# A change to a kernel

A Trainium2 kernel in raw Bass. Each change is traced through the code before it is run; then its result is given, and at the end why.

## The inputs

From the reference program:

~~~python
kernel_name = 'mk_vit_tower_cls_d1_tok_img256_r4_c111fc'
~~~

The reference program's inputs, by name, type and shape:

~~~text
x: float32 [128, 64, 64, 3]
cls_tok: float32 [1, 1, 64]
L0_tok_fc0_w: float32 [3, 32]
L0_tok_fc0_b: float32 [32]
L0_tok_ln0_g: float32 [32]
L0_tok_ln0_b: float32 [32]
L0_tok_w1r: float32 [4, 32, 32, 12, 12]
L0_tok_w1i: float32 [4, 32, 32, 12, 12]
L0_tok_w2r: float32 [4, 32, 32, 12, 12]
L0_tok_w2i: float32 [4, 32, 32, 12, 12]
L0_tok_conv_w: float32 [4, 32, 32]
L0_tok_conv_b: float32 [4, 32]
L0_tok_ln_g: float32 [4, 32]
L0_tok_ln_b: float32 [4, 32]
L0_tok_fc1_w: float32 [32, 128]
L0_tok_fc1_b: float32 [128]
L0_tok_fc2_w: float32 [128, 64]
L0_tok_fc2_b: float32 [64]
L0_tok_fc3_w: float32 [64, 1]
L0_tok_fc3_b: float32 [1]
L0_attn_W_xproj: float32 [64, 64]
L0_attn_W_xbproj: float32 [16, 64]
L0_attn_W_dt: float32 [64, 16]
L0_attn_b_dt: float32 [64]
L0_attn_A_log: float32 [64, 16]
L0_attn_D_skip: float32 [64]
L0_attn_W_out: float32 [64, 64]
L0_ffn_ln1_w: float32 [64]
L0_ffn_ln2_w: float32 [64]
L0_ffn_wq: float32 [64, 64]
L0_ffn_wk: float32 [32, 64]
L0_ffn_wv: float32 [32, 64]
L0_ffn_wo: float32 [64, 64]
L0_ffn_router_w: float32 [8, 64]
L0_ffn_w1: float32 [8, 170, 64]
L0_ffn_w2: float32 [8, 64, 170]
L0_ffn_w3: float32 [8, 170, 64]
~~~

## The kernel

This version passes the check below. Parts that the changes do not touch are left out, as marked.

~~~python
from collections import namedtuple
from contextlib import ExitStack
import concourse.bass as bass
import numpy as np
from concourse import mybir
F32 = mybir.dt.float32
ACT = mybir.ActivationFunctionType
ALU = mybir.AluOpType
AX = mybir.AxisListType
NI = 128
S = 64
C = 32
LAYERS = 4
NK = 13
NY = 12
T26 = 2 * NK
B24 = 2 * NY
PX = 2048
CH = 512
MODE = 4 * C
EPS = 1e-5
def constants():
    x = np.arange(S)
    ang = 2 * np.pi / S
    bx = np.zeros((S, NK, 2))
    by = np.zeros((S, NY, 2))
    for k in range(NK):
# ... lines 28 to 34 left out
    forward = bx.reshape(S, NK, 2).transpose(0, 2, 1).reshape(S, T26)
# ... lines 36 to 44 left out
    t["center"] = np.eye(C) - 1.0 / C
# ... lines 46 to 69 left out
    t["combine"] = m.reshape(128, 512)
    return {k: v.astype(np.float32) for k, v in t.items()}
def mixing_weights(w1r, w1i, w2r, w2i):
    out = np.zeros((w1r.shape[0], NY, 4, C, NK, C), np.float32)
# ... lines 74 to 77 left out
    return out.reshape(w1r.shape[0], NY, 4 * C, NK * C)
def build_tokenizer(nc, io, place, h0, debug=None):
    pairs = NI // 2
    halves = pairs // 2
    with ExitStack() as ctx:
        def sb(name, shape):
            return ctx.enter_context(nc.sbuf_tensor("sb_" + name, shape, F32))
        def sem(name):
            return ctx.enter_context(nc.semaphore(name))
        table = sb("table", [128, max(p[2] for p in place.values())])
        def const(name):
            r, a, b = place[name]
            return table[0:r, a:b]
        act_d = nc.dram_tensor("act_scratch", (pairs, 128, PX), F32).ap()
        x_d = nc.dram_tensor("spectrum_in", (NI, NY, 4 * C * NK), F32).ap()
# ... lines 93 to 100 left out
        conv_raw = sb("conv_raw", [C, C])
        conv_rep = sb("conv_rep", [C, 128])
        conv_col = sb("conv_col", [128, C])
        conv_block = sb("conv_block", [128, 128])
        bias_raw = sb("bias_raw", [C, 1])
        bias_cols = sb("bias_cols", [C, 128])
        ones = sb("ones", [128, 128])
        gain = sb("gain", [128, 1])
        shift = sb("shift", [128, 1])
# ... lines 110 to 132 left out
        f2_sb = [sb(f"f2_sb{p}", [112, 16 * T26]) for p in range(2)]
        dense1 = [sb(f"dense1_{p}", [128, CH]) for p in range(4)]
        dense2 = [sb(f"dense2_{p}", [128, CH]) for p in range(4)]
        head_rows = [sb(f"head_rows{h}", [128, CH]) for h in range(2)]
        w_raw = [sb(f"w_raw{p}", [128, NK * C]) for p in range(2)]
        w_sum = [sb(f"w_sum{p}", [128, NK]) for p in range(2)]
        w_cen = [sb(f"w_cen{p}", [128, NK * C]) for p in range(2)]
        w_mix = [sb(f"w_mix{p}", [128, NK * MODE]) for p in range(2)]
        x_in = [sb(f"x_in{p}", [NI, NK * MODE]) for p in range(2)]
        x_t = [sb(f"x_t{p}", [128, 4 * NI]) for p in range(2)]
        y_sb = [sb(f"y_sb{p}", [NI, NK * MODE]) for p in range(2)]
        H = [ctx.enter_context(nc.psum_tensor(f"H{j}", [128, CH], F32)) for j in range(4)]
        TC = ctx.enter_context(nc.psum_tensor("TC", [128, CH], F32))
        TP = ctx.enter_context(nc.psum_tensor("TP", [128, CH], F32))
        M = [ctx.enter_context(nc.psum_tensor(f"M{j}", [128, CH], F32)) for j in range(2)]
# ... lines 148 to 153 stand in the diff
        conv_pe = sem("conv_pe")
        ld = [sem(f"pixels_in{p}") for p in range(2)]
        zl = [sem(f"z_loaded{p}") for p in range(2)]
        st_a = [sem(f"act_stored{p}") for p in range(2)]
        st_x = [sem(f"f2_stored{p}") for p in range(2)]
        st_h = [sem(f"head_stored{p}") for p in range(2)]
        a_done = sem("stepA_done")
        v_ready = sem("v_ready")
        h_ready = sem("h_ready")
        sq_ready = sem("sq_ready")
        var_ready = sem("var_ready")
        rstd_ready = sem("rstd_ready")
        unit_ready = sem("unit_ready")
        tc_ready = sem("tc_ready")
        act_ready = sem("act_ready")
# ... lines 169 to 177 left out
        w_in = [sem(f"w_in{p}") for p in range(2)]
# ... lines 179 to 183 left out
        w_mix_s = sem("w_mixed")
# ... lines 185 to 191 left out
        fc2_act = sem("fc2_act")
        fc3_done = sem("fc3_done")
        fold_pe = sem("fold_pe")
        fold_set = sem("fold_set")
        head_ready = sem("head_ready")
        def at_least(eng, s, n):
            if not isinstance(n, int) or n > 0:
                eng.wait_ge(s, n)
        images = io["x"].rearrange("(n i) h w c -> n (i h) (w c)", i=2)
        y_view = y_d.rearrange("(n i) q f -> n q i f", i=2)
        heads = h0.rearrange("n x y -> (n x y)").rearrange("(n h w v f) -> n h v w f", h=2, w=4, v=2, f=CH)
        x_view = x_d.rearrange("(n i) y m -> n i y m", i=2)
        GROUPS = [(0, 4), (4, 4), (8, 4), (12, 1)]
        def sp_load(e, P, p, n, first):
            if first:
# ... lines 207 to 214 stand in the diff
        def sp_store_act(e, P, p, n):
            e.wait_ge(act_ready, 8 * P + 4 * p + 4)
            e.dma_start(act_d[n], act_out[p][:, :]).then_inc(st_a[p], 16)
        def sp_store_spectrum(e, P, p, n):
            e.wait_ge(f2_ready, 2 * P + p + 1)
            for i in range(2):
                e.dma_start(x_d[n * 2 + i].rearrange("y (b m) -> (y b) m", b=4),
                            f2_sb[p][64 * i:64 * i + 48, :]).then_inc(st_x[p], 16)
        def sp_store(e, P, p, n, last):
            if last:
                for half in range(2):
                    e.wait_ge(head_ready, 2 * n + half + 1)
                    for v in range(2):
                        e.dma_start(heads[n][half, v], head_rows[half][v:128:32, :]).then_inc(st_h[half], 16)
                return
            sp_store_act(e, P, p, n)
            sp_store_spectrum(e, P, p, n)
        PAIRS0 = LAYERS * pairs
        HEAD0 = 4 * PAIRS0
        def pe_first(e, P, p, front, back, back2):
            it = 2 * P + p
            g0 = 4 * it
            def images_turned():
# ... lines 238 to 240 left out
                for u in range(2):
                    e.transpose(M[u][0:96, 0:128], image_in[p][:, 96 * u:96 * u + 96],
                                const("ident")).then_inc(a_done, 1)
            def lift(c, q, j):
                at_least(e, unit_ready, c - 3)
                e.matmul(H[j][:, :], image_t[q][:, 128 * (j // 2):128 * (j // 2) + 128],
                         fc0_block[:, 512 * (j % 2):512 * (j % 2) + 512],
                         start=True, stop=True).then_inc(h_ready, 1)
            def to_channels(c, k):
                e.wait_ge(px_ready, c + 1)
                at_least(e, act_ready, c)
                for u in range(4):
                    mm = e.transpose(TC[:, 128 * u:128 * u + 128], act_px[k % 2][:, 128 * u:128 * u + 128],
                                     const("ident"))
                mm.then_inc(tc_ready, 1)
            def forward_x(k, pr):
                if k == 0:
                    at_least(e, gathered, 2 * pr)
                elif k == 2:
# ... lines 260 to 262 left out
                for h in range(2):
                    dst = TP[64 * h:64 * h + 52, :].rearrange("p (c y) -> p y c", y=32)[:, at:at + 16, :]
                    mm = e.matmul(dst, const("f1"), src[:, :, 16 * h:16 * h + 16], start=True, stop=True,
                                  skip_group_check=True)
                mm.then_inc(fx_done, 1)
            def turn(pr):
# ... lines 269 to 272 left out
                for u in range(2):
                    for b in range(4):
                        at = 128 * (4 * u + b)
                        mm = e.transpose(M[u][:, 128 * b:128 * b + 116], spread[0:116, at:at + 128],
                                         const("ident")[0:116, 0:116])
                    mm.then_inc(f1_done, 1)
            def forward_y(pr):
                e.wait_ge(f1_ready, 2 * pr + 2)
                for i in range(2):
                    src = f1_sb[:, :].rearrange("p (c i t) -> p c i t", c=16, i=2)[:, :, i, :]
                    mm = e.matmul(M[1][64 * i:64 * i + 48, 0:16 * T26], const("f2"), src, start=True, stop=True,
# ... lines 284 to 312 left out
        def act_first(e, P, p, front, back, back2):
            it = 2 * P + p
            g0 = 4 * it
            def squares(c, j):
                e.wait_ge(h_ready, c + 1)
                at_least(e, var_ready, c - 1)
                e.activation(square[j % 2][:, :].rearrange("p (y c) -> p y c", c=C + 1)[:, :, 0:C],
                             H[j][:, :].rearrange("p (y c) -> p y c", c=C), ACT.Square,
                             scale=float(C) ** -0.5).then_inc(sq_ready, 1)
            def gather(half, pr):
                e.wait_ge(fx_done, 4 * pr + 2 * half + 2)
                at_least(e, f1_done, 2 * pr)
                e.activation(spread[0:116, :].rearrange("p (c y) -> p c y", c=16)[:, :, 32 * half:32 * half + 32],
                             TP[0:116, :].rearrange("p (c y) -> p c y", c=16), ACT.Copy).then_inc(gathered, 1)
# ... lines 327 to 331 left out
            def spectrum(q, pr, stored):
                e.wait_ge(f2_done, pr + 1)
                at_least(e, st_x[q], stored)
                e.activation(f2_sb[q][:, :], M[1][0:112, 0:16 * T26], ACT.Copy).then_inc(f2_ready, 1)
            def channels_out(c, q, k):
                e.wait_ge(tc_ready, c + 1)
                if k == 0:
                    at_least(e, st_a[q], 16 * (P if p else P - 1))
# ... lines 340 to 368 left out
        def dve_first(e, P, p, front, back, back2):
# ... lines 370 to 375 left out
            def normal(c, k):
# ... lines 377 to 379 left out
                e.tensor_tensor(rows, H[k][:, :].rearrange("p (y c) -> p y c", c=C),
                                rstd[k][:, :].unsqueeze(2).to_broadcast([128, 16, C]), ALU.mult).then_inc(unit_ready, 1)
                e.wait_ge(unit_ready, c + 1)
                e.tensor_tensor(rows, rows, gain_row[:, :].unsqueeze(1).to_broadcast([128, 16, C]),
# ... lines 384 to 386 left out
                e.tensor_tensor(act_px[k % 2][:, :].rearrange("p (y c) -> p y c", c=C), rows,
                                shift_row[:, :].unsqueeze(1).to_broadcast([128, 16, C]), ALU.add).then_inc(px_ready, 1)
# ... lines 389 to 404 left out
        def pe_mid(e, P, p, front, back, back2, layer):
            it = 2 * P + p
            g0 = 4 * it
            def inverse_x(u):
                if u == 0:
                    e.wait_ge(zl[p], 32 * (P - halves + 1))
# ... lines 411 to 413 left out
                gb = const("gb").rearrange("q (h t n) -> q t h n", h=2, t=2)
# ... lines 415 to 420 left out
            def conv(j):
# ... lines 422 to 425 left out
                for u in range(4):
                    b = 4 * j + u
                    e.matmul(H[j][:, 128 * u:128 * u + 128], act_in[p][:, 128 * b:128 * b + 128],
                             conv_block[:, :], start=(u == 0), stop=False, skip_group_check=True)
            def inverse_y(j):
# ... lines 431 to 433 left out
                e.matmul(H[j][:, :], const("ga")[at:at + 52, :], v_sb[at:at + 52, CH * (j // 2):CH * (j // 2) + CH],
                         start=False, stop=True, skip_group_check=True).then_inc(h_ready, 1)
            def to_channels(c, q, k):
                e.wait_ge(px_ready, c + 1)
                at_least(e, act_ready, c)
                for u in range(4):
                    mm = e.transpose(TC[:, 128 * u:128 * u + 128], act_px[k % 2][:, 128 * u:128 * u + 128],
                                     const("ident"))
                mm.then_inc(tc_ready, 1)
            def forward_x(k, pr):
                if k == 0:
                    at_least(e, gathered, 2 * pr)
                elif k == 2:
# ... lines 447 to 449 left out
                for h in range(2):
                    dst = TP[64 * h:64 * h + 52, :].rearrange("p (c y) -> p y c", y=32)[:, at:at + 16, :]
                    mm = e.matmul(dst, const("f1"), src[:, :, 16 * h:16 * h + 16], start=True, stop=True,
                                  skip_group_check=True)
                mm.then_inc(fx_done, 1)
            def turn(pr):
# ... lines 456 to 459 left out
                for u in range(2):
                    for b in range(4):
                        at = 128 * (4 * u + b)
                        mm = e.transpose(M[u][:, 128 * b:128 * b + 116], spread[0:116, at:at + 128],
                                         const("ident")[0:116, 0:116])
                    mm.then_inc(f1_done, 1)
            def forward_y(pr):
                e.wait_ge(f1_ready, 2 * pr + 2)
                for i in range(2):
                    src = f1_sb[:, :].rearrange("p (c i t) -> p c i t", c=16, i=2)[:, :, i, :]
                    mm = e.matmul(M[1][64 * i:64 * i + 48, 0:16 * T26], const("f2"), src, start=True, stop=True,
# ... lines 471 to 506 left out
        def act_mid(e, P, p, front, back, back2):
# ... lines 508 to 510 left out
            def squares(j):
                e.wait_ge(h_ready, g0 + j + 1)
                at_least(e, var_ready, g0 + j - 1)
                e.activation(square[j % 2][:, :].rearrange("p (y c) -> p y c", c=C + 1)[:, :, 0:C],
                             H[j][:, :].rearrange("p (y c) -> p y c", c=C), ACT.Square,
# ... lines 516 to 520 left out
            def gather(half, pr):
                e.wait_ge(fx_done, 4 * pr + 2 * half + 2)
                at_least(e, f1_done, 2 * pr)
                e.activation(spread[0:116, :].rearrange("p (c y) -> p c y", c=16)[:, :, 32 * half:32 * half + 32],
                             TP[0:116, :].rearrange("p (c y) -> p c y", c=16), ACT.Copy).then_inc(gathered, 1)
# ... lines 526 to 530 left out
            def spectrum(q, pr, stored):
                e.wait_ge(f2_done, pr + 1)
                at_least(e, st_x[q], stored)
                e.activation(f2_sb[q][:, :], M[1][0:112, 0:16 * T26], ACT.Copy).then_inc(f2_ready, 1)
            def channels_out(c, q, k):
                e.wait_ge(tc_ready, c + 1)
                if k == 0:
                    at_least(e, st_a[q], 16 * (P if p else P - 1))
# ... lines 539 to 577 left out
        def dve_mid(e, P, p, front, back, back2):
# ... lines 579 to 584 left out
            def normal(c, k):
# ... lines 586 to 588 left out
                e.tensor_tensor(rows, H[k][:, :].rearrange("p (y c) -> p y c", c=C),
                                rstd[k][:, :].unsqueeze(2).to_broadcast([128, 16, C]), ALU.mult).then_inc(unit_ready, 1)
                e.wait_ge(unit_ready, c + 1)
                e.tensor_tensor(rows, rows, gain_row[:, :].unsqueeze(1).to_broadcast([128, 16, C]),
                                ALU.mult).then_inc(scaled, 1)
                e.wait_ge(scaled, c + 1)
                e.tensor_tensor(rows, rows, shift_row[:, :].unsqueeze(1).to_broadcast([128, 16, C]),
# ... lines 596 to 607 left out
        FC1 = (M[0], M[1], TP, H[3])
        def pe_last(e, P, p, front, back, back2, layer):
# ... lines 610 to 612 left out
            def inverse_x(u):
                if u == 0:
                    e.wait_ge(zl[p], 32 * (P - halves + 1))
# ... lines 616 to 618 left out
                gb = const("gb").rearrange("q (h t n) -> q t h n", h=2, t=2)
                for g in range(4):
                    z = z_in[p][:, 52 * (4 * u + g):52 * (4 * u + g) + 52]
                    for t in range(2):
                        mm = e.matmul(H[2][64 * t:64 * t + 52, 128 * g:128 * g + 128], z, gb[:, t], start=True,
                                      stop=True, skip_group_check=True)
                mm.then_inc(a_done, 1)
            def conv(j):
# ... lines 627 to 630 left out
                for u in range(4):
                    b = 4 * j + u
                    e.matmul(H[j % 2][:, 128 * u:128 * u + 128], act_in[p][:, 128 * b:128 * b + 128],
                             conv_block[:, :], start=(u == 0), stop=False, skip_group_check=True)
            def inverse_y(j):
# ... lines 636 to 638 left out
                e.matmul(H[j % 2][:, :], const("ga")[at:at + 52, :], v_sb[at:at + 52, CH * (j // 2):CH * (j // 2) + CH],
                         start=False, stop=True, skip_group_check=True).then_inc(h_ready, 1)
            def to_channels(c, k):
                e.wait_ge(unit_ready, c + 1)
                at_least(e, act_ready, c)
                for u in range(4):
                    mm = e.transpose(TC[:, 128 * u:128 * u + 128], unit[k % 2][:, 128 * u:128 * u + 128],
                                     const("ident"))
# ... lines 647 to 661 left out
            def dense3_of(c):
                e.wait_ge(fc2_act, 2 * (c - HEAD0) + 2)
                for w in range(4):
                    mm = e.matmul(H[2][32 * w:32 * w + 32, :], fc3_pad[:, :], dense2[w][:, :],
# ... lines 666 to 714 left out
        def act_last(e, P, p, front, back, back2):
            it = 2 * P + p
            g0 = 4 * it
            def intermediate(u):
                e.wait_ge(a_done, 2 * it + u + 1)
                v = v_sb[:, :].rearrange("r (y g c) -> r g y c", g=8, c=4)[:, 4 * u:4 * u + 4]
                e.activation(v, H[2][0:116, :].rearrange("r (g y c) -> r g y c", g=4, c=4),
                             ACT.Copy).then_inc(v_ready, 1)
            def squares(j):
                e.wait_ge(h_ready, g0 + j + 1)
                at_least(e, var_ready, g0 + j - 1)
                e.activation(square[j % 2][:, :].rearrange("p (y c) -> p y c", c=C + 1)[:, :, 0:C],
                             H[j % 2][:, :].rearrange("p (y c) -> p y c", c=C), ACT.Square,
# ... lines 728 to 761 left out
        def dve_last(e, P, p, front, back, back2):
# ... lines 763 to 769 left out
            def normal(c, k):
                e.wait_ge(rstd_ready, c + 1)
                at_least(e, tc_ready, c - 1)
                e.tensor_tensor(unit[k % 2][:, :].rearrange("p (y c) -> p y c", c=C),
                                H[k % 2][:, :].rearrange("p (y c) -> p y c", c=C),
                                rstd[k][:, :].unsqueeze(2).to_broadcast([128, 16, C]), ALU.mult).then_inc(unit_ready, 1)
# ... lines 776 to 778 left out
            def copy_heads(half, ago):
                e.wait_ge(fc3_done, 2 * (local - ago) + half + 1)
                at_least(e, st_h[half], 32 * (local - ago))
                e.tensor_scalar(head_rows[half][:, :], H[2][:, :], fc3_bias[:, 0:1], None,
# ... lines 783 to 811 left out
                e.tensor_tensor(rstd[j][:, :], var[j][:, :], minus_half[:, :], ALU.pow).then_inc(rstd_ready, 1)
        def since(eng, s, before, n):
            if not isinstance(n, int) or n > 0:
                eng.wait_ge(s, before + n)
        def sp_mix_load(e, m, p, layer):
            q, ky = 2 * m + p, 2 * m + p
            if not (isinstance(m, int) and m == 0):
                since(e, w_cen_s, NY * layer, q - 1)
                e.dma_start(w_raw[p][:, :], io["w_mix"][layer, ky]).then_inc(w_in[p], 16)
            since(e, xt_pe, 4 * NY * layer, 4 * (q - 1))
            e.dma_start(x_in[p][:, :], x_d[:, ky, :]).then_inc(x_inq[p], 16)
        def sp_mix_store(e, m, p, layer):
            ky = 2 * m + p
            e.wait_ge(y_s, 4 * NY * layer + 4 * ky + 4)
            e.dma_start(y_d.rearrange("n (y q) f -> n y q f", q=8)[:, ky], y_sb[p][:, :].rearrange("n (q f) -> n q f", q=8)).then_inc(y_out[p], 16)
# ... lines 827 to 836 stand in the diff
            zero = isinstance(m, int) and q == 0
            e.wait_ge(x_inq[p], 16 * (NY // 2 * layer + m + 1))
            xv = x_in[p][:, :].rearrange("n (m k) -> n m k", k=NK)
            def turn(s):
                k0, n = GROUPS[s]
                since(e, xt_s, 4 * q0, 4 * q + s - 1)
                for k in range(k0, k0 + n):
# ... lines 844 to 849 stand in the diff
                    turn(s + 1)
                e.wait_ge(xt_s, 4 * (q0 + q) + s + 1)
                e.wait_ge(w_mix_s, 4 * (q0 + q) + 4)
                since(e, y_s, 4 * q0, 4 * q + s - 1)
                for k in range(k0, k0 + n):
                    dc = zero and k == 0
                    mm = e.matmul(H[2 + s % 2][0:NI, 128 * (k - k0):128 * (k - k0) + 128],
                                  x_t[s % 2][:, NI * (k - k0):NI * (k - k0) + NI],
                                  w_mix[p][:, 128 * k:128 * k + 128], start=True, stop=not dc, skip_group_check=True)
                    if dc:
                        mm = e.matmul(H[2][0:NI, 0:2 * C], bias_cols[:, 0:NI], const("center_dc"),
                                      start=False, stop=True, skip_group_check=True)
                mm.then_inc(y_pe, 1)
                if more and s == 1:
                    pe_combine(e, m + p, 1 - p, layer)
        def act_mix(e, m, p, layer):
            q, q0 = 2 * m + p, NY * layer
            def turned(s):
                n = GROUPS[s][1]
                e.wait_ge(xt_pe, 4 * (q0 + q) + s + 1)
                since(e, y_pe, 4 * q0, 4 * q + s - 1)
                e.activation(x_t[s % 2][:, 0:NI * n], H[s % 2][:, 0:NI * n], ACT.Copy).then_inc(xt_s, 1)
            turned(0)
            for s, (k0, n) in enumerate(GROUPS):
                if s < 3:
                    turned(s + 1)
                e.wait_ge(y_pe, 4 * (q0 + q) + s + 1)
                if s == 0:
                    since(e, y_out[p], 16 * (NY // 2) * layer, 16 * m)
                e.activation(y_sb[p][:, :].rearrange("n (q k a) -> n k q a", k=NK, a=2)[:, k0:k0 + n],
                             H[2 + s % 2][0:NI, 0:128 * n].rearrange("n (k q a) -> n k q a", k=n, a=2),
                             ACT.Copy).then_inc(y_s, 1)
        def dve_center(e, m, p, layer):
            q, q0 = 2 * m + p, NY * layer
            e.wait_ge(w_in[p], 16 * (NY // 2 * layer + m + 1))
            raw = w_raw[p][:, :].rearrange("r (k o) -> r k o", o=C)
            e.tensor_reduce(w_sum[p][:, :], raw, AX.X, ALU.add).then_inc(w_sum_s, 1)
            e.wait_ge(w_sum_s, q0 + q + 1)
            since(e, combined, 4 * q0, 4 * (q - 1))
            e.scalar_tensor_tensor(out=w_cen[p][:, :].rearrange("r (k o) -> r k o", o=C),
                                   in0=w_sum[p][:, :].unsqueeze(2).to_broadcast([128, NK, C]), scalar=-1.0 / C,
# ... lines 891 to 930 stand in the diff
                step(m, 0, True, m > 0, m > 0)
                step(m, 1, True, True, m > 0)
            with fori(2, halves) as m:
                step(m, 0, True, True, True)
                step(m, 1, True, True, True)
            step(halves, 0, False, True, True)
            step(halves, 1, False, False, True)
        def whole_pass(fori, start, step):
            step(start, 0, True, False, False)
            step(start, 1, True, True, False)
            with fori(1, halves) as m:
                step(start + m, 0, True, True, True)
                step(start + m, 1, True, True, True)
            step(start + halves, 0, False, True, True)
        def last_pass(fori, step):
            start = LAYERS * halves
            step(start, 0, True, False, False)
            step(start, 1, True, True, False)
            with fori(1, halves) as m:
                step(start + m, 0, True, True, True)
                step(start + m, 1, True, True, True)
            step(start + halves, 0, False, True, True)
        block = ctx.enter_context(nc.Block())
        @block.sync
        def _(e):
            fori = e.Fori
            e.dma_start(table[:, :], io["tables"]).then_inc(table_in, 16)
            e.dma_start(fc0_rows[0:3, :], io["fc0_w"]).then_inc(param_in, 16)
            e.dma_start(fc0_rows[3:4, :], io["fc0_b"].unsqueeze(0)).then_inc(param_in, 16)
            e.wait_ge(set_up, 5)
            for g in range(4):
                e.dma_start(fc1_rep[32 * g:32 * g + 32, :], io["fc1_w"]).then_inc(param_in, 16)
            e.dma_start(fc1_bias[:, :], io["fc1_b"].unsqueeze(1)).then_inc(param_in, 16)
            e.dma_start(fc2_w[:, :], io["fc2_w"]).then_inc(param_in, 16)
            for g in range(2):
# ... lines 966 to 973 stand in the diff
                        sp_load(e, 0, p, p, True)
                    sp_load(e, 1, 0, 2, True)
                    with fori(0, halves - 2) as m:
                        sp_store_act(e, m, 0, 2 * m)
                        sp_load(e, m + 1, 1, 2 * m + 3, True)
                        sp_store_spectrum(e, m, 0, 2 * m)
                        sp_store_act(e, m, 1, 2 * m + 1)
                        sp_load(e, m + 2, 0, 2 * m + 4, True)
                        sp_store_spectrum(e, m, 1, 2 * m + 1)
                    sp_store_act(e, halves - 2, 0, 2 * halves - 4)
                    sp_load(e, halves - 1, 1, 2 * halves - 1, True)
                    sp_store_spectrum(e, halves - 2, 0, 2 * halves - 4)
# ... lines 986 to 992 stand in the diff
                for p in range(2):
                    sp_store(e, base + halves - 1, p, 2 * (halves - 1) + p, last)
            def sp_step(first, last, base, m):
                for p in range(2):
# ... lines 997 to 1004 stand in the diff
                        sp_mix_store(e, m, p, layer)
                for p in range(2):
# ... lines 1007 to 1019 stand in the diff
            layer_body(LAYERS - 1, True)
            for p in range(2):
                e.wait_ge(st_h[p], 32 * pairs)
        @block.tensor
        def _(e):
            fori = e.Fori
            e.wait_ge(table_in, 16)
            e.wait_ge(set_up, 5)
            for bank in (*M, TP):
                e.matmul(bank[:, :], zeros[:, 0:128], zeros[:, :], start=True, stop=True)
            e.matmul(TP[0:97, 0:C], const("rinp"), fc0_center[:, :], start=True, stop=True).then_inc(prep_pe, 1)
# ... lines 1031 to 1047 stand in the diff
                    for p in range(2):
                        pe_mix(e, m, p, layer, True)
                for p in range(2):
                    pe_mix(e, NY // 2 - 1, p, layer, p == 0)
                if last:
                    last_pass(fori, lambda *at: pe_last(e, *at, layer))
                else:
                    whole_pass(fori, halves * (layer + 1), lambda *at: pe_mid(e, *at, layer))
            with fori(0, LAYERS - 1) as layer:
                body(layer, False)
            body(LAYERS - 1, True)
        @block.scalar
# ... lines 1060 to 1066 stand in the diff
                for p in range(2):
                    act_mix(e, 0, p, layer)
# ... lines 1069 to 1077 stand in the diff
                    whole_pass(fori, halves * (layer + 1), lambda *at: act_mid(e, *at))
            with fori(0, LAYERS - 1) as layer:
                body(layer, False)
            body(LAYERS - 1, True)
        @block.vector
        def _(e):
            fori = e.Fori
            e.memset(fc3_pad[:, :], 0.0).then_inc(set_up, 1)
            e.memset(image_t[0][96:97, :], 1.0)
            e.memset(image_t[1][96:97, :], 1.0).then_inc(set_up, 1)
            e.memset(zeros[:, :], 0.0)
            for p in range(2):
                e.memset(square[p][:, :].rearrange("p (y c) -> p y c", c=C + 1)[:, :, C:C + 1], EPS)
            e.memset(ones[:, :], 1.0).then_inc(set_up, 1)
            e.memset(minus_half[:, :], -0.5)
            e.wait_ge(param_in, 32)
            e.tensor_reduce(fc0_mean[:, :], fc0_rows[:, :], AX.X, ALU.add).then_inc(set_up, 1)
            e.wait_ge(set_up, 4)
            e.scalar_tensor_tensor(out=fc0_center[:, :], in0=fc0_mean[:, 0:1].to_broadcast([4, C]), scalar=-1.0 / C,
                                   in1=fc0_rows[:, :], op0=ALU.mult, op1=ALU.add).then_inc(set_up, 1)
            e.wait_ge(prep_pe, 1)
            e.tensor_copy(fc0_rep[:, :], TP[0:97, 0:C]).then_inc(set_up, 1)
            e.wait_ge(set_up, 6)
# ... lines 1101 to 1112 stand in the diff
                def two_ky(m, more):
                    dve_center(e, m, 1, layer)
                    dve_mix(e, m, 0, layer)
# ... lines 1116 to 1126 stand in the diff
                    whole_pass(fori, halves * (layer + 1), lambda *at: dve_mid(e, *at))
            with fori(0, LAYERS - 1) as layer:
                body(layer, False)
            body(LAYERS - 1, True)
        @block.gpsimd
        def _(e):
            fori = e.Fori
            e.wait_ge(set_up, 7)
            step = lambda P, p, front, *at: pool_step(e, P, p, front)
            first_pass(fori, step)
            with fori(0, LAYERS - 1) as layer:
                whole_pass(fori, halves * (layer + 1), step)
            last_pass(fori, step)
T = S + 1
D = S
NS = 16
# ... lines 1143 to 1232 left out
def build_block(nc, io, tplace, wplace, eplace, h0, out):
    groups = NI // GI
    with ExitStack() as ctx:
        def sb(name, shape):
            return ctx.enter_context(nc.sbuf_tensor("blk_" + name, shape, F32))
        def sem(name):
            return ctx.enter_context(nc.semaphore("b_" + name))
# ... lines 1240 to 1242 left out
        def const(name):
            r, a, b = tplace[name]
            return tables[0:r, a:b]
# ... lines 1246 to 1331 left out
        def wait(e, name, g, c=None):
            e.wait_ge(sig[name], PER[name] * g + (PER[name] if c is None else c))
# ... lines 1334 to 1355 left out
        def active(w):
            return (True, True, True) if not isinstance(w, int) else \
# ... lines 1358 to 1368 left out
        def _(e):
            e.dma_start(tables[:, :], io["block_tables"]).then_inc(loaded, 16)
            e.dma_start(weights[:, :], io["block_weights"]).then_inc(loaded, 16)
# ... lines 1372 to 1385 left out
            def window(w, scan, attn, moe, *after):
                gs, gx = w + 1, w - 1
                old = moe and not (isinstance(gx, int) and gx == 0)
                if old and not scan:
                    store(gx - 1)
                if scan:
# ... lines 1392 to 1404 left out
                    if isinstance(gs, int) and gs == 0:
                        e.dma_start(experts[:, :], io["expert_weights"]).then_inc(experts_in, 16)
                    if old:
                        e.wait_ge(stored, 16 * gx)
                    if not isinstance(gs, int) or gs < groups - 1:
# ... lines 1410 to 1416 left out
        def _(e):
# ... lines 1418 to 1420 left out
            e.matmul(B[2][:, 0:128], wt("wq"), const("rot"), start=True, stop=True)
            e.matmul(B[3][:, 0:128], wt("wk"), const("rot"), start=True, stop=True).then_inc(prep_pe, 1)
            e.wait_ge(prep, 12)
            def mean_of(bank, src):
                return e.matmul(B[bank][:, 0:TOK], const("mean"), src[:, :], start=True, stop=True)
# ... lines 1426 to 1432 left out
            def expert_slot(g, n):
                x, k = n // PARTS, n % PARTS
                if n == 0:
                    e.wait_ge(experts_in, 16)
                    wait(e, "residual", g)
                    e.matmul(B[4][:, 0:TOK], const("ident"), res[:, :], start=True, stop=False, skip_group_check=True)
# ... lines 1439 to 1457 left out
            def features_turned(g):
                wait(e, "feat", g)
                for q in range(Q):
                    mm = e.transpose(B[4][0:T, 128 * q:128 * q + 128], feat[:, T * q:T * q + T], const("ident"))
                mm.then_inc(sig["feat_turned"], 1)
            def scan_slot(g, n, attn):
                if n == SKIP_AT:
                    if attn is not None:
# ... lines 1466 to 1468 left out
                    e.matmul(B[7][:, 0:TOK], const("ident"), h_in[:, :], start=False, stop=False,
# ... lines 1470 to 1477 left out
            def attention_slot(g, n):
# ... lines 1479 to 1488 left out
                if TURN_AT <= n <= TURN_AT + GI:
                    m = n - TURN_AT
                    if m < GI:
# ... lines 1492 to 1495 left out
                        for h in range(NH):
                            mm = e.transpose(B[5][0:T, T * h:T * h + T],
                                             sc[:, T * (NH * m + h):T * (NH * m + h) + T], const("ident")[0:T, 0:T])
# ... lines 1499 to 1538 left out
            def window(w, scan, attn, moe, scan1, attn1, moe1):
                gs, ga, gx = w + 1, w, w - 1
                old = moe and not (isinstance(gx, int) and gx == 0)
# ... lines 1542 to 1566 left out
                if moe:
                    wait(e, "gate", gx)
                    for q in range(Q):
                        mm = e.transpose(B[3][0:2 * NE, T * q:T * q + T], lg[5][:, 2 * NE * q:2 * NE * (q + 1)],
                                         const("ident")[0:T, 0:T])
# ... lines 1572 to 1596 left out
        def _(e):
# ... lines 1598 to 1622 left out
            def window(w, scan, attn, moe, scan1, attn1, moe1):
                gs, ga, gx = w + 1, w, w - 1
                old = moe and not (isinstance(gx, int) and gx == 0)
# ... lines 1626 to 1709 left out
        def _(e):
# ... lines 1711 to 1714 left out
            for h in range(NH):
                e.tensor_scalar(wo_head[h][:, :], wt("wo"), const("head")[:, h:h + 1], None, ALU.mult).then_inc(prep, 1)
            e.wait_ge(prep_act, 1)
            e.tensor_scalar(neg_a[:, :], neg_a[:, :], -1.0, None, ALU.mult).then_inc(prep, 1)
            for x in range(NE):
                cp = e.tensor_copy(pick[:, 128 * x:128 * x + 128].rearrange("p (i d) -> p i d", i=2),
                                   const("ident")[0:2 * NE, 0:2 * NE].rearrange("p (i e) -> p i e", i=2)[:, :, x:x + 1]
                                   .to_broadcast([2 * NE, 2, D]))
            cp.then_inc(prep, 1)
            e.tensor_copy(by_token(h_in[:, :])[:, :, 0:1], wt("cls").unsqueeze(1).to_broadcast([128, Q, 1]))\
# ... lines 1725 to 1727 left out
            def over(ap):
                return ap.unsqueeze(2).to_broadcast([T, GI, NE])
# ... lines 1730 to 1755 left out
            def rope(g, k, dst):
                cos = const("cos").unsqueeze(1).to_broadcast([128, Q, T])
                sin = const("sin").unsqueeze(1).to_broadcast([128, Q, T])
# ... lines 1759 to 1765 left out
            def scan_slot(g, n, attn):
                if n in DRIVE_AT:
# ... lines 1768 to 1772 left out
                    e.tensor_tensor(rows, rows, du[:, :].unsqueeze(1).to_broadcast([128, NC, TOK]),
# ... lines 1774 to 1788 left out
                if n == H1_AT:
                    if attn is not None:
# ... lines 1791 to 1793 left out
            def attention_slot(g, n):
# ... lines 1795 to 1798 left out
                if n == 0:
                    for i in range(2):
                        e.tensor_scalar(q_image[i][:, :], qf[:, :], const("image")[:, i:i + 1], None, ALU.mult)\
                            .then_inc(sig["q_image"], 1)
                if n in KEYS_AT:
                    q = KEYS_AT.index(n)
                    wait(e, "rope", g)
                    e.tensor_tensor(kx[:, NH * T * q:NH * T * (q + 1)].rearrange("p (h t) -> p h t", t=T),
                                    kf[:, T * q:T * q + T].unsqueeze(1).to_broadcast([128, NH, T]),
                                    const("heads").unsqueeze(2).to_broadcast([128, NH, T]), ALU.mult)\
                        .then_inc(sig["kx"], 1)
                if MASK_AT <= n < MASK_AT + GI:
                    m = n - MASK_AT
                    wait(e, "scores", g, m + 1)
                    e.tensor_tensor(rows_v[:, NH * m:NH * m + NH, :],
                                    B[5 + m % 2][0:T, 0:NH * T].rearrange("t (h s) -> t h s", s=T),
                                    const("causal").unsqueeze(1).to_broadcast([T, NH, T]), ALU.add)\
                        .then_inc(sig["masked"], 1)
                if n in SHIFT_AT:
# ... lines 1818 to 1822 left out
                    e.tensor_tensor(rows_h, rows_h, peak_h.unsqueeze(2).to_broadcast([T, Q * NH, T]), ALU.subtract)\
# ... lines 1824 to 1832 left out
                if n in WEIGHT_AT:
# ... lines 1834 to 1836 left out
                    e.tensor_tensor(rows_h, rows_h, rc_h.unsqueeze(2).to_broadcast([T, Q * NH, T]), ALU.mult)\
# ... lines 1838 to 1853 left out
            def gate_steps(g):
# ... lines 1855 to 1859 left out
                order = const("order").unsqueeze(1).to_broadcast([T, GI, NE])
# ... lines 1861 to 1876 left out
                def first():
# ... lines 1878 to 1889 left out
                return shifted, probabilities, first, second
            def window(w, scan, attn, moe, scan1, attn1, moe1):
                gs, ga, gx = w + 1, w, w - 1
                shifted, probabilities, first, second = gate_steps(gx)
# ... lines 1894 to 1923 left out
                if moe:
                    probabilities()
                    first()
# ... lines 1927 to 1949 left out
        def _(e):
            def window(w, scan, attn, moe, *after):
# ... lines 1952 to 1963 left out
                def driven(k):
                    e.wait_ge(bb_in[k], 32 * (gs + 1))
                    rows = wide(rows_bb, k).rearrange("p (n t) -> p n t", t=TOK)
                    e.tensor_tensor(rows, rows, dub[:, :].unsqueeze(1).to_broadcast([128, NC, TOK]),
# ... lines 1968 to 1981 left out
_TOKENIZER = ['x', 'fc0_w', 'fc0_b', 'ln0_g', 'ln0_b', 'conv_w', 'conv_b', 'ln_g', 'ln_b', 'fc1_w', 'fc1_b',
              'fc2_w', 'fc2_b', 'fc3_w', 'fc3_b']
_OUTS = [((NI, T, D), 'float32')]
def build(nc, io, out, place, block_place, weight_place, expert_place):
    h0 = nc.dram_tensor("tokens", (NI, S, S), F32).ap()
    build_tokenizer(nc, io, place, h0)
    build_block(nc, io, block_place, weight_place, expert_place, h0, out)
def kernel(**inputs):
# ... lines 1990 to 1996 left out
    laid["w_mix"] = mixing_weights(*(a['L0_tok_' + name] for name in ('w1r', 'w1i', 'w2r', 'w2i')))
# ... lines 1998 to 2001 left out
    arrays, io = {}, {}
    for name, v in laid.items():
        v = _np.ascontiguousarray(v)
        arrays[f"in_{name}_dram"] = v
        io[name] = nc.dram_tensor(f"in_{name}_dram", v.shape, _mybir.dt.from_np(v.dtype), kind="ExternalInput").ap()
    outs = [nc.dram_tensor(f"out_{i}_dram", shape, _mybir.dt.from_np(_np.dtype(dtype)), kind="ExternalOutput").ap()
            for i, (shape, dtype) in enumerate(_OUTS)]
    build(nc, io, outs[0], place, block_place, weight_place, expert_place)
    r = _run(nc, [arrays], core_ids=[0])
    return r.results[0]["out_0_dram"]
~~~

## The check

Each version is built for the chip and then run in the instruction-level simulator with its race detector on. The run must end, and the outputs must be finite and agree with the reference within bounds. A version can fail by a data race, a semaphore race, a deadlock, NaN or inf, wrong values, a read of memory that it has not written, or a refusal by the build. The simulator fills memory that was never written with NaN and refuses most reads of bytes that still belong to an earlier tile.

## Change 1, to the kernel above

~~~diff
--- before.py
+++ after.py
@@ -148,6 +148,7 @@
         table_in = sem("table_in")
         param_in = sem("param_in")
         layer_in = sem("layer_in")
+        conv_in = sem("conv_in")
         set_up = sem("set_up")
         prep_pe = sem("prep_pe")
         conv_set = sem("conv_set")
@@ -207,8 +208,12 @@
                 at_least(e, a_done, 4 * P + 2 * p - 2)
                 e.dma_start(image_in[p][:, :], images[n]).then_inc(ld[p], 16)
                 return
+            sp_load_act(e, P, p, n)
+            sp_load_spectrum(e, p, n)
+        def sp_load_act(e, P, p, n):
             at_least(e, h_ready, 8 * P + 4 * p - 4)
             e.dma_start(act_in[p][:, :], act_d[n]).then_inc(ld[p], 16)
+        def sp_load_spectrum(e, p, n):
             for i in range(2):
                 e.dma_start(z_in[p][:, :].rearrange("q (g i m) -> q i g m", g=8, i=2)[:, i],
                             y_d[n * 2 + i].rearrange("q (g m) -> q g m", g=8)).then_inc(zl[p], 16)
@@ -827,10 +832,11 @@
         COMBINED = (TC, TP, M[0], M[1])
         def pe_combine(e, m, p, layer):
             q, q0 = 2 * m + p, NY * layer
+            banks = H if isinstance(m, int) and q == 0 else COMBINED
             e.wait_ge(w_cen_s, q0 + q + 1)
             for s in range(4):
                 since(e, w_mix_s, 4 * q0, 4 * (q - 1) + s + 1)
-                e.matmul(COMBINED[s][:, 0:NK * C], const("combine")[:, 128 * s:128 * s + 128], w_cen[p][:, :],
+                e.matmul(banks[s][:, 0:NK * C], const("combine")[:, 128 * s:128 * s + 128], w_cen[p][:, :],
                          start=True, stop=True).then_inc(combined, 1)
         def pe_mix(e, m, p, layer, more):
             q, q0 = 2 * m + p, NY * layer
@@ -844,6 +850,8 @@
                     mm = e.transpose(H[s % 2][:, NI * (k - k0):NI * (k - k0) + NI], xv[:, :, k],
                                      const("ident")[0:NI, 0:NI])
                 mm.then_inc(xt_pe, 1)
+            if zero:
+                e.wait_ge(w_mix_s, 4 * q0 + 4)
             turn(0)
             for s, (k0, n) in enumerate(GROUPS):
                 if s < 3:
@@ -891,40 +899,36 @@
                                    in1=raw, op0=ALU.mult, op1=ALU.add).then_inc(w_cen_s, 1)
         def dve_mix(e, m, p, layer):
             q, q0 = 2 * m + p, NY * layer
+            banks = H if isinstance(m, int) and q == 0 else COMBINED
             since(e, y_pe, 4 * q0, 4 * (q - 1))
             for s in range(4):
                 e.wait_ge(combined, 4 * (q0 + q) + s + 1)
                 a, b = s // 2, s % 2
                 e.tensor_copy(w_mix[p][:, :].rearrange("r (k b c g a) -> r k b g c a", k=NK, b=2, c=4, g=8)[:, :, b, :, :, a],
-                              COMBINED[s][:, 0:NK * C].rearrange("r (k g c) -> r k g c", g=8, c=4)).then_inc(w_mix_s, 1)
-        def sp_layer(e, n, layer, norm):
-            if layer is not None:
-                e.dma_start(conv_raw[:, :], io["conv_w"][layer]).then_inc(layer_in, 16)
-                e.dma_start(bias_raw[:, :], io["conv_b"][layer].unsqueeze(1)).then_inc(layer_in, 16)
+                              banks[s][:, 0:NK * C].rearrange("r (k g c) -> r k g c", g=8, c=4)).then_inc(w_mix_s, 1)
+        def sp_rows(e, norm):
             g, b = norm
-            for u in range(4):
-                if layer is not None and u < 2:
-                    e.wait_ge(st_a[u], 16 * halves * (layer + 1))
-                elif layer is not None:
-                    e.wait_ge(st_x[u - 2], 32 * halves * (layer + 1))
-                e.dma_start(gain[32 * u:32 * u + 32, :], g.unsqueeze(1)).then_inc(layer_in, 16)
-                e.dma_start(shift[32 * u:32 * u + 32, :], b.unsqueeze(1)).then_inc(layer_in, 16)
             e.dma_start(gain_row[:, :], g.partition_broadcast(128)).then_inc(layer_in, 16)
             e.dma_start(shift_row[:, :], b.partition_broadcast(128)).then_inc(layer_in, 16)
+        def sp_conv(e, layer):
+            e.dma_start(conv_raw[:, :], io["conv_w"][layer]).then_inc(conv_in, 16)
+            e.dma_start(bias_raw[:, :], io["conv_b"][layer].unsqueeze(1)).then_inc(conv_in, 16)
+            for p in range(2):
+                e.dma_start(w_raw[p][:, :], io["w_mix"][layer, p]).then_inc(w_in[p], 16)
         def dve_layer(e, n):
-            e.wait_ge(layer_in, 160 + 192 * (n + 1))
+            e.wait_ge(conv_in, 32 * (n + 1))
             e.tensor_copy(conv_rep[:, :].rearrange("o (g c) -> o g c", g=4),
                           conv_raw[:, :].unsqueeze(1).to_broadcast([C, 4, C])).then_inc(conv_set, 1)
             e.tensor_scalar(bias_cols[:, :], ones[0:C, :], bias_raw[:, 0:1], None, ALU.mult).then_inc(conv_set, 1)
             e.wait_ge(conv_pe, n + 1)
-            e.tensor_copy(conv_col[:, :], TP[:, 0:C]).then_inc(conv_set, 1)
+            e.tensor_copy(conv_col[:, :], H[0][:, 0:C]).then_inc(conv_set, 1)
             e.wait_ge(conv_set, 4 * n + 3)
             e.tensor_tensor(conv_block[:, :].rearrange("p (g o) -> p g o", g=4),
                             const("maskc").rearrange("p (g o) -> p g o", g=4),
                             conv_col[:, :].unsqueeze(1).to_broadcast([128, 4, C]), ALU.mult).then_inc(conv_set, 1)
         def pe_layer(e, n):
             e.wait_ge(conv_set, 4 * n + 2)
-            e.matmul(TP[:, 0:C], conv_rep[:, :], const("center"), start=True, stop=True).then_inc(conv_pe, 1)
+            e.matmul(H[0][:, 0:C], conv_rep[:, :], const("center"), start=True, stop=True).then_inc(conv_pe, 1)
             e.wait_ge(conv_set, 4 * n + 4)
         def first_pass(fori, step):
             for m in range(2):
@@ -966,8 +970,12 @@
                 e.dma_start(fc2_bias[64 * g:64 * g + 64, :], io["fc2_b"].unsqueeze(1)).then_inc(param_in, 16)
                 e.dma_start(fc3_pad[64 * g:64 * g + 64, g:g + 1], io["fc3_w"]).then_inc(param_in, 16)
             e.dma_start(fc3_bias[:, :], io["fc3_b"].partition_broadcast(128)).then_inc(param_in, 16)
-            sp_layer(e, 0, None, (io["ln0_g"], io["ln0_b"]))
-            def one_pass(first, last, start):
+            for u in range(4):
+                e.dma_start(gain[32 * u:32 * u + 32, :], io["ln_g"][LAYERS - 1].unsqueeze(1)).then_inc(param_in, 16)
+                e.dma_start(shift[32 * u:32 * u + 32, :], io["ln_b"][LAYERS - 1].unsqueeze(1)).then_inc(param_in, 16)
+            sp_rows(e, (io["ln0_g"], io["ln0_b"]))
+            sp_conv(e, 0)
+            def one_pass(first, last, start, layer=None):
                 base = start
                 if first:
                     for p in range(2):
@@ -986,7 +994,9 @@
                     sp_store(e, halves - 2, 1, 2 * halves - 3, False)
                 else:
                     for p in range(2):
-                        sp_load(e, base, p, p, False)
+                        sp_load_spectrum(e, p, p)
+                    if not last:
+                        sp_conv(e, layer + 1)
                     if halves > 1:
                         with fori(0, halves - 1) as m:
                             sp_step(first, last, base, m)
@@ -997,8 +1007,6 @@
                     sp_load(e, base + m + 1, p, 2 * (m + 1) + p, first)
                     sp_store(e, base + m, p, 2 * m + p, last)
             def mix(layer):
-                for p in range(2):
-                    sp_mix_load(e, 0, p, layer)
                 with fori(0, NY // 2 - 1) as m:
                     for p in range(2):
                         sp_mix_load(e, m + 1, p, layer)
@@ -1007,13 +1015,18 @@
                     sp_mix_store(e, NY // 2 - 1, p, layer)
             def layer_body(layer, last):
                 for p in range(2):
-                    e.dma_start(w_raw[p][:, :], io["w_mix"][layer, p]).then_inc(w_in[p], 16)
+                    e.wait_ge(st_x[p], 32 * halves * (layer + 1))
+                for p in range(2):
+                    sp_mix_load(e, 0, p, layer)
                 e.wait_ge(act_ready, 8 * halves * (layer + 1))
-                sp_layer(e, layer + 1, layer, (io["ln_g"][layer], io["ln_b"][layer]))
+                sp_rows(e, (io["ln_g"][layer], io["ln_b"][layer]))
+                for p in range(2):
+                    e.wait_ge(st_a[p], 16 * halves * (layer + 1))
+                    sp_load_act(e, halves * (layer + 1), p, p)
                 mix(layer)
                 for p in range(2):
                     e.wait_ge(y_out[p], 16 * (NY // 2) * (layer + 1))
-                one_pass(False, last, halves * (layer + 1))
+                one_pass(False, last, halves * (layer + 1), layer)
             one_pass(True, False, 0)
             with fori(0, LAYERS - 1) as layer:
                 layer_body(layer, False)
@@ -1031,17 +1044,15 @@
             e.wait_ge(set_up, 7)
             first_pass(fori, lambda *at: pe_first(e, *at))
             def body(layer, last):
-                e.wait_ge(h_ready, 8 * halves * (layer + 1))
                 e.wait_ge(unit_ready, 8 * halves * (layer + 1))
+                pe_layer(e, layer)
+                pe_combine(e, 0, 0, layer)
                 e.wait_ge(act_ready, 8 * halves * (layer + 1))
                 e.wait_ge(f2_ready, 2 * halves * (layer + 1))
-                pe_layer(e, layer)
                 if last:
-                    e.wait_ge(param_in, 16 * 13)
-                    e.wait_ge(layer_in, 160 + 192 * LAYERS)
+                    e.wait_ge(param_in, 16 * 21)
                     e.matmul(TC[:, 0:1], fc1_rep[0:C, :], shift[0:C, 0:1], start=True, stop=True).then_inc(fold_pe, 1)
                     e.wait_ge(fold_set, 2)
-                pe_combine(e, 0, 0, layer)
                 for p in range(2):
                     pe_mix(e, 0, p, layer, True)
                 with fori(1, NY // 2 - 1) as m:
@@ -1060,7 +1071,6 @@
         def _(e):
             fori = e.Fori
             e.preload_act_table_set("gelu_and_others")
-            e.wait_ge(layer_in, 160)
             e.wait_ge(set_up, 3)
             first_pass(fori, lambda *at: act_first(e, *at))
             def body(layer, last):
@@ -1069,9 +1079,8 @@
                 with fori(1, NY // 2) as m:
                     for p in range(2):
                         act_mix(e, m, p, layer)
-                e.wait_ge(layer_in, 160 + 192 * (layer + 1))
                 if last:
-                    e.wait_ge(param_in, 16 * 13)
+                    e.wait_ge(param_in, 16 * 21)
                     e.wait_ge(fold_set, 2)
                     last_pass(fori, lambda *at: act_last(e, *at))
                 else:
@@ -1101,12 +1110,13 @@
             e.tensor_tensor(fc0_block[:, :].rearrange("p (y c) -> p y c", c=C),
                             const("maski").unsqueeze(2).to_broadcast([97, 32, C]),
                             fc0_rep[:, :].unsqueeze(1).to_broadcast([97, 32, C]), ALU.mult).then_inc(set_up, 1)
-            e.wait_ge(layer_in, 160)
+            e.wait_ge(layer_in, 32)
             first_pass(fori, lambda *at: dve_first(e, *at))
             def body(layer, last):
                 dve_layer(e, layer)
+                dve_center(e, 0, 0, layer)
                 if last:
-                    e.wait_ge(param_in, 16 * 13)
+                    e.wait_ge(param_in, 16 * 21)
                     e.tensor_scalar(fc1_scaled[:, :], fc1_rep[:, :], gain[:, 0:1], None, ALU.mult).then_inc(fold_set, 1)
                     e.wait_ge(fold_pe, 1)
                     e.tensor_tensor(fc1_shifted[:, :], TC[:, 0:1], fc1_bias[:, :], ALU.add).then_inc(fold_set, 1)
@@ -1116,11 +1126,11 @@
                     if more:
                         dve_center(e, m + 1, 0, layer)
                     dve_mix(e, m, 1, layer)
-                dve_center(e, 0, 0, layer)
                 two_ky(0, True)
                 with fori(1, NY // 2 - 1) as m:
                     two_ky(m, True)
                 two_ky(NY // 2 - 1, False)
+                e.wait_ge(layer_in, 32 * (layer + 2))
                 if last:
                     last_pass(fori, lambda *at: dve_last(e, *at))
                 else:
~~~

### Trace

1. The diff in order.
 - Semaphore `conv_in` is added.
 - `sp_load` splits into `sp_load_act` (`act_in`, `ld`) and `sp_load_spectrum` (`z_in`, `zl`).
 - `pe_combine` and `dve_mix` use the `H` banks for q=0.
 - `pe_mix` gains a wait on `w_mix_s` for q=0.
 - `sp_layer` becomes `sp_rows` (`layer_in`, 2 DMAs) and `sp_conv` (`conv_in`, 2 DMAs, plus `w_raw`/`w_in`).
 - The conv product moves from `TP` to `H[0]`.
 - `gain`/`shift` load once on `param_in`.
 - `one_pass`, `mix` and `layer_body` are reordered on SP.
 - The PE body puts `pe_layer` and `pe_combine` before the `act_ready`/`f2_ready` waits and drops the `h_ready` wait.
 - The scalar `layer_in` waits go. The vector `layer_in` wait moves after the mix, and `dve_center(0,0)` moves up.

2. `param_in` count. fc0 gives 2, fc1_rep 4, fc1_bias 1, fc2_w 1, the g loop 4 and fc3_bias 1, which is 13. The u loop adds 8, giving 21, and all three waits say 16 * 21. The early `wait_ge(param_in, 32)` on vector could be met by later DMAs only if they were issued before it. SP holds them behind `set_up` 5, which vector increments after that wait. The count closes.

3. Does anything in early passes need the old per-layer `gain`/`shift`? Printed first and mid `normal` use `gain_row` and `shift_row` on vector. Only the fold reads `gain[:, 0:1]` and `shift[0:C, 0:1]`, in the last layer. The last pass used `ln_g[layer]` with layer=3, and the single load takes `LAYERS - 1`, also 3. The middle of the scalar `channels_out` is left out, but its input already carries gain and shift. The values stay the same.

4. `layer_in` now adds 32 initially and 32 per layer. Vector waits for 32, then 32*(layer+2): 64 for layer 0 and 160 for layer 3. `sp_rows` in layer L follows `act_ready` 8*halves*(L+1). That chain runs `px_ready`, `tc_ready`, `act_ready`, so vector's reads of the rows are finished and its previous `layer_in` wait has passed. There is neither a WAR hazard nor an ambiguous wait.

5. `conv_in`: `sp_conv(0)` gives 32, and `dve_layer(n)` waits 32*(n+1). `sp_conv(layer+1)` runs inside `one_pass` when not last, so layers 1, 2 and 3 are loaded. Could it overwrite `conv_raw`, `bias_raw` or `w_raw` while vector reads them? It follows both `y_out` waits at 96*(layer+1). Those follow all `y_s`, hence all `y_pe`, hence `w_mix_s` for q=11. Vector has by then done `dve_layer` and every center. The overwrite is ordered.

6. `w_in[p]`: one load from `sp_conv` and five from `sp_mix_load(m+1)`, so 6 per layer. Center q waits 16*(6*layer+m+1): 16 at m=0 of layer 0, 96 at m=5, 112 at layer 1. The q=2 load waits `w_cen_s` ≥ 12*layer+1, so center q=0 has read `w_raw[0]` and passed its wait. `sp_mix_load(e, 0, ...)` has integer m 0 and skips `w_raw`, so nothing is loaded twice.

7. x loads: `layer_body` waits `st_x[p]` 32*halves*(layer+1) for both p, two DMAs per pair and halves pairs per p. All of `x_d` has landed. The old readers of `x_in` finished before the previous layer's `y_out` wait. `x_inq` still gets 6 per layer.

8. Early act loads: each waits `st_a[p]` 16*halves*(layer+1), so `act_d[0]` and `act_d[1]` are complete. The `h_ready` bound is 8P-4 for p=0 and 8P for p=1, with P=halves*(layer+1). Both are reached by the preceding pass, which SP's `act_ready` wait already implies. `ld[p]` receives the same halves increments per pass, since `one_pass` now issues only the spectrum for the first pairs. Could it meet an earlier pixel wait? All those waits preceded `act_ready`. This closes too.

9. `z_in` first loads: `sp_load_spectrum` has no `h_ready` wait of its own. In `sp_load` it follows `sp_load_act`'s 8P+4p-4 bound. In `one_pass` it follows the `y_out` waits, which come after all previous-pass PE work. Data in `y_d` and freedom of `z_in` both hold.

10. `H[0]` for conv: PE waits `unit_ready` 8*halves*(layer+1). The instruction that increments `unit_ready` is vector's read of `H[k]`. It depends on `rstd_ready`, behind `var_ready` and scalar's `squares`. Thus both readers are off all four banks, and dropping `h_ready`, PE's own signal, loses nothing. Vector copies `H[0]` after `conv_pe`, and PE waits `conv_set` 4n+4 before combining into `H[0]`. Scalar touches `H` next only after `xt_pe`. No bank collision appears here.

11. `conv_block` is overwritten after `conv_pe`. PE's earlier reads precede that matmul, and the Trainium skill's TensorE page says matmuls complete in program order.

12. q=0 combine: `w_cen_s` 12*layer+1 comes from the moved `dve_center`, ahead of the fold. `since` arguments are -3, -2, -1, 0, all skipped. Each bank uses 416 of 512 columns. Vector's `dve_mix(0,0)` has m=0 as an integer and reads `H` too. For q=1, reached through `pe_combine(m+p=0, 1)`, both sides choose `COMBINED`; in loops m is symbolic and both choose `COMBINED`. Banks match.

13. Is `H` reused too soon? `turn(0)` writes `H[0]`, but `if zero` waits `w_mix_s` 4*q0+4, which is all four q=0 copies. y outputs into `H[2]` and `H[3]` come later. For q=1, TC, TP and M are written after `act_ready` and `f2_ready`; `gathered` and f1 reads precede `f2_ready`. Those reads are finished.

14. Is there a cycle at that new wait? Vector runs `dve_layer`, center 0, the fold if last, center q=1 (w_in[1] already loaded, `combined` argument 0 skipped), then the q=0 copies. PE has issued the combines before both fold and wait. The fold needs `TC` after `act_ready`, and `fold_set` reaches 2 on vector without needing the mix. SP's loads wait only on passes already finished. There is no cycle.

15. Operands: the PSUM outputs are fp32 matmuls, vector reads one PSUM input per copy, and SBUF allocations are unchanged. One semaphore is added; the total is not fully printed.

16. The riskiest new access is the q=0 combine sharing `H` with conv and turns. It is closed by `unit_ready`, `conv_set` 4n+4 and `e.wait_ge(w_mix_s, 4 * q0 + 4)`. No fault was found, so the forecast is a pass, with residual doubt over left-out scalar lines.

Verdict before the run: it passes the check (chance of passing: 88 in 100).

### Result

The version passed the check. It also gave the right result on a Trainium2 chip.

## Why change 1 passed

A near version deadlocked:

~~~text
DeadlockException: Deadlock detected!
simulate(): machine quiescent with 42 timeline(s) still parked — deadlock:
  core 0 I-12044: parked on SemWait { wait: SyncWait { sync_type: semaphore, id: 143, ant_name: Some("w_centered"), wait_mode: sem_ge_reg, wait_value: None, wait_reg: Some("SP_tmp_520") }, receive_overhead_ns: 0 }
  core 0 I-2203: parked on SemWait { wait: SyncWait { sync_type: semaphore, id: 143, ant_name: Some("w_centered"), wait_mode: sem_ge_imm, wait_value: Some(37), wait_reg: None }, receive_overhead_ns: 29 }
[cut]
~~~

From that version to this one:

~~~diff
--- before.py
+++ after.py
@@ -1115,4 +1115,5 @@
             def body(layer, last):
                 dve_layer(e, layer)
+                dve_center(e, 0, 0, layer)
                 if last:
                     e.wait_ge(param_in, 16 * 21)
@@ -1126,5 +1127,4 @@
                         dve_center(e, m + 1, 0, layer)
                     dve_mix(e, m, 1, layer)
-                dve_center(e, 0, 0, layer)
                 two_ky(0, True)
                 with fori(1, NY // 2 - 1) as m:
~~~

The easiest place to break was the last layer. PE now issues `pe_combine(e, 0, 0, layer)` before the fold matmul. That combine starts with `e.wait_ge(w_cen_s, q0 + q + 1)`, which at layer 3 is 12*3+1 = 37. Vector's fold waits `fold_pe`, which PE increments only after the combine. Vector must therefore produce increment 37 before the fold, and `dve_center(e, 0, 0, layer)` directly after `dve_layer(e, layer)` does so. Its own input comes from `sp_conv`, issued before SP's waits of this mix, so no cycle remains.

The near version kept that call after the fold. PE then waited for `w_centered` 37, vector waited for `fold_pe`, and neither could move. The message shows an immediate wait for 37 on `w_centered` (likely PE's) and a register wait on the same semaphore with `SP_tmp_520`. The latter is likely the SP load for q=2, `since(e, w_cen_s, NY * layer, q - 1)`, also 37. Vector's own wait lies in the cut part. Layers 0 to 2 have no fold, which fits the value 37.

The deciding rule comes from the code: each engine's wait must be met by an increment that does not lie behind a wait on that same engine's later work. The version also gave the right result on a chip.

The trace in hindsight. Steps 12 and 14 decided it: the center "ahead of the fold", and PE's combines before the fold. They name the very order whose reversal hung the near version. Step 14 has one false phrase, "SP's loads wait only on passes already finished": `sp_mix_load` for q=2 waits `w_cen_s` at 12*layer+1 and `xt_pe` at 48*layer+4, and later loads wait for higher counts of both, all within the current mix. The conclusion survives because centers q=0 and q=1 need only the `sp_conv` loads. Steps 3, 10 and 13 rest partly on left-out lines of the scalar and vector bodies; the simulator pass and the chip result support them there. The unprinted semaphore total of step 15 is settled by the build.

To carry over. When a matmul with its wait is moved ahead of a two-way handshake on one engine, check that the partner engine issues the awaited increment before its side of that handshake, in the special last-layer branch too.
